# A change to a kernel

A Trainium2 kernel in Tile for eight cores. Each change is traced through the code before it is run; then its result is given, and at the end why.

## The inputs

From the reference program:

~~~python
kernel_name = 'mk_recurrent_d1_jaxref_r4_2a51d3'
~~~

The reference program's inputs, by name, type and shape, before any split over the cores:

~~~text
L0_attn_x: bfloat16 [8, 512, 512]
L0_attn_Wq: bfloat16 [512, 256]
L0_attn_Wk: bfloat16 [512, 256]
L0_attn_Wkg1: bfloat16 [512, 16]
L0_attn_Wkg2: bfloat16 [16, 256]
L0_attn_bkg2: bfloat16 [256]
L0_attn_Wv: bfloat16 [512, 512]
L0_attn_Wg: bfloat16 [512, 512]
L0_attn_bg: bfloat16 [512]
L0_attn_Wo: bfloat16 [512, 512]
L0_attn_ln1_w: bfloat16 [512]
L0_attn_ln2_w: bfloat16 [512]
L0_attn_W1: bfloat16 [512, 1408]
L0_attn_W3: bfloat16 [512, 1408]
L0_attn_W2: bfloat16 [1408, 512]
L0_ffn_U: bfloat16 [8, 512, 64]
L0_ffn_V: bfloat16 [8, 64, 512]
L0_ffn_W1: bfloat16 [512, 512]
L0_ffn_b1: bfloat16 [512]
L0_ffn_W2: bfloat16 [512, 8]
L0_ffn_b2: bfloat16 [8]
~~~

## The kernel

This version passes the check below. Lines that stand in the diff are not repeated here, as marked.

~~~python
import math
import concourse.bass as bass
import concourse.tile as tile
from concourse import mybir
from concourse.replica_groups import get_cc_xor_peer_info
BF = mybir.dt.bfloat16
F32 = mybir.dt.float32
ACT = mybir.ActivationFunctionType
ALU = mybir.AluOpType
AX = mybir.AxisListType
EPS = 1e-5
ET = mybir.EngineType
def input_shard_spec():
    return {"L0_attn_x": (("core_a", "core_b", "hbm"), None, None)}
def kernel(tc, ins, outs):
    nc = tc.nc
    ins = {k: v[tuple(slice(None) for _ in v.shape)] for k, v in ins.items()}
    out = outs[0]
    x = ins["L0_attn_x"]
    pe, act, dve, pool, sp = nc.tensor, nc.scalar, nc.vector, nc.gpsimd, nc.sync
# ... lines 21 to 36 stand in the diff
    xs = sb.tile([128, 4, 512], BF, name="xs")
    xr = x[0].rearrange("(a p) d -> a p d", p=128)
    for a, e in enumerate((sp, act, sp, act)):
        e.dma_start(out=xs[:, a, :], in_=xr[a])
    def wload(eng, key, k, n):
        t = sb.tile([128, k, n], BF, name="w_" + key)
        eng.dma_start(out=t[:], in_=ins[key].rearrange("(k p) n -> p k n", p=128))
        return t
# ... lines 45 to 61 stand in the diff
    w2 = wload(sp, "L0_attn_W2", 11, 512)
    def const(shape, name, dt=BF):
        return sb.tile(shape, dt, name=name)
    cbias = const([128, 5], "cbias", F32)
    for i, val in enumerate((EPS, EPS * EPS, 1.0, math.log(32 ** -0.5), 0.0)):
        pool.memset(cbias[:, i:i + 1], val)
    pvb = sb.tile([128, 18], BF, name="pvb")
    off = {}
    o = 0
    for key, k in (("L0_attn_ln1_w", 4), ("L0_attn_bkg2", 2), ("L0_ffn_b1", 4), ("L0_attn_bg", 4), ("L0_attn_ln2_w", 4)):
        off[key] = o
        o += k
    def load_vec(key, k):
        pool.dma_start(out=pvb[:, off[key]:off[key] + k], in_=ins[key].rearrange("(k p) -> p k", p=128))
    def pvec(key, i, n=1):
        return pvb[:, off[key] + i:off[key] + i + n]
    ident = const([128, 128], "ident")
    pool.memset(ident[:], 0.0)
    pool.affine_select(out=ident[:], in_=ident[:], compare_op=ALU.not_equal, fill=1.0, base=0,
# ... lines 81 to 86 stand in the diff
                           pattern=[[-step, nb], [0, width]], channel_multiplier=1)
        pool.affine_select(out=t, in_=t, compare_op=ALU.is_ge, fill=0.0, base=step - 1,
                           pattern=[[step, nb], [0, width]], channel_multiplier=-1)
    bk16 = const([128, 8, 32], "bk16")
    band(bk16[:], 1.0, 8, 16, 32)
    tmask = const([128, 2, 128], "tmask")
    for hh in range(2):
        pool.tensor_copy(out=tmask[0:64, hh, :], in_=bk16[0:64, 0:4, :].rearrange("p a b -> p (a b)"))
        pool.tensor_copy(out=tmask[64:128, hh, :], in_=bk16[64:128, 4:8, :].rearrange("p a b -> p (a b)"))
    pmask = const([128, 2], "pmask", F32)
    pm4 = const([128, 4, 2], "pm4", F32)
    pool.tensor_copy(out=pm4[:], in_=bk16[:, :, 0].rearrange("p (a b) -> p a b", b=2))
    pool.tensor_tensor(out=pm4[:, 0:2], in0=pm4[:, 0:2], in1=pm4[:, 2:4], op=ALU.add)
    pool.tensor_tensor(out=pmask[:], in0=pm4[:, 0], in1=pm4[:, 1], op=ALU.add)
    cau = const([128, 128], "cau")
    pool.memset(cau[:], 1.0)
    pool.affine_select(out=cau[:], in_=cau[:], compare_op=ALU.is_ge, fill=0.0, base=0,
                       pattern=[[1, 128]], channel_multiplier=-1)
    causal = const([128, 64], "causal")
    pool.tensor_copy(out=causal[0:64, :], in_=cau[0:64, 0:64])
    pool.tensor_copy(out=causal[64:128, :], in_=cau[64:128, 64:128])
    load_vec("L0_ffn_b1", 4)
    b2b = sb.tile([128, 8], BF, name="b2b")
    pool.dma_start(out=b2b[:], in_=ins["L0_ffn_b2"].partition_broadcast(128))
    load_vec("L0_attn_bg", 4)
    load_vec("L0_attn_ln2_w", 4)
    wsum = sb.tile([128, 4, 16, 16], F32, name="wsum", tag="tA")
    wvv = wv[:].rearrange("p k (h d) -> p k h d", d=32)
    pool.tensor_tensor(out=wsum[:], in0=wvv[:, :, :, 0:16], in1=wvv[:, :, :, 16:32], op=ALU.add)
    for n in (8, 4, 2, 1):
        pool.tensor_tensor(out=wsum[:, :, :, 0:n], in0=wsum[:, :, :, 0:n], in1=wsum[:, :, :, n:2 * n], op=ALU.add)
    pool.tensor_scalar(out=wsum[:, :, :, 0:1], in0=wsum[:, :, :, 0:1], scalar1=1.0 / 32, scalar2=None, op0=ALU.mult)
    for k in range(4):
        pool.tensor_tensor(out=wvv[:, k], in0=wvv[:, k], in1=wsum[:, k, :, 0:1].to_broadcast([128, 16, 32]), op=ALU.subtract)
    nhalf = const([128, 4], "nhalf", F32)
    pool.memset(nhalf[:], -0.5)
    bd32 = const([128, 4, 32], "bd32")
    band(bd32[:], 1.0 / 32.0, 4, 32, 32)
    jsel = const([128, 4, 16], "jsel")
    pool.memset(jsel[:], 0.0)
    for g in range(4):
        pool.tensor_copy(out=jsel[:, g, 4 * g:4 * g + 4], in_=bd32[:, :, 0])
    rsel = const([16, 4, 128], "rsel")
    band(rsel[:].rearrange("p g (a b) -> p (g a) b", b=32), 1.0, 16, 1, 32)
    sel8 = const([8, 4, 128], "sel8")
    band(sel8[:].rearrange("p g (a b) -> p (g a) b", b=64), 1.0, 8, 1, 64)
    recv = sb.tile([128, 7, 2048], BF, name="recv")
    fin = sb.tile([128, 4, 512], BF, name="fin", tag="tM")
    units = [(0, 0, 512), (1, 0, 512), (2, 0, 512), (3, 0, 256), (3, 256, 256)]
    with tc.collective(replica_groups=[list(range(8))], shared_outs=[recv[:]], sems=len(units)) as cc:
        compute(locals())
        recv4 = recv[:].rearrange("p r (a d) -> p r a d", a=4)
        for arm in tc.SwitchCoreId([ET.Pool, ET.SP], n=128):
            rank = arm.logical % 8
            if rank == 0:
                cc.wait_entry_barrier(synchronizes=[recv[:]])
            for u, (a, c0, cn) in enumerate(units):
                cs = slice(c0, c0 + cn)
                if rank:
                    info = get_cc_xor_peer_info(arm.logical, rank)
                    cc.remote_dma(recv4[:, rank - 1, a, cs], fin[:, a, cs], remote_sem=cc.sems[u],
                                  pid=info.peer_pid, routing_id=info.peer_routing_id, dma_engine_mask=info.peer_dma_mask)
                else:
                    inc = sum(bin(get_cc_xor_peer_info(arm.logical ^ r, r).peer_dma_mask).count("1") for r in range(1, 8))
                    sp.dma_start(out=out[0, a * 128:a * 128 + 128, cs], in_=fin[:, a, cs])
# ... lines 152 to 170 stand in the diff
            dve.bn_stats(out=st[:, a, :], in_=xs[:, a, :])
            dve.bn_aggr(out=mv[:, a, :], in_=st[:, a, :])
        s = slice(2 * half, 2 * half + 2)
# ... lines 174 to 214 stand in the diff
    G = sb.tile([128, 2, 512], F32, name="G", tag="tG")
    D = sb.tile([128, 2, 512], F32, name="D", tag="tD")
    Gv = G[:].rearrange("p h (c t) -> p h c t", t=64)
    Dv = D[:].rearrange("p h (c t) -> p h c t", t=64)
    eq = sb.tile([128, 2, 512], BF, name="eq")
    ek = sb.tile([128, 2, 512], BF, name="ek")
    dc = sb.tile([128, 2, 7], F32, name="dc")
    zs = []
    for hh in range(2):
        z = psb([128, 512], F32, "z")
        pe.matmul(z[:], lhsT=wkg2[:, hh * 128:hh * 128 + 128], rhs=g1s[:], start=True, stop=True)
        zs.append(z)
# ... lines 227 to 324 stand in the diff
                for par in range(2):
                    slot = al * 4 + hh * 2 + par
                    for e in range(2):
                        tsl = slice(a * 128 + e * 64, a * 128 + e * 64 + 64)
                        for rg in range(4):
                            r = slice(32 * rg, 32 * rg + 32)
                            pe.matmul(banks[rg][64 * e:64 * e + 64, slot, :], lhsT=kt[r, hh, tsl], rhs=qm[r, hh, par, tsl],
                                      start=True, stop=True, tile_position=(32 * rg, 64 * e))
        return banks
# ... lines 334 to 377 stand in the diff
            if c == 0:
                continue
            for hh in range(2):
                for j in range(2):
                    first = hh == 0 and c in (1, 2)
                    pe.matmul(ob[e][j][:, hh, a, :], lhsT=T[64 * j:64 * j + 64, c, hh, :],
                              rhs=qt[64 * j:64 * j + 64, hh, c * 64:c * 64 + 64],
                              start=first, stop=False, skip_group_check=True)
    for a in range(4):
        for rg in range(4):
            for hh in range(2):
                for par in range(2):
                    head = hh * 8 + rg * 2 + par
                    jg = head % 4
                    pair = (head // 4) % 2
                    slot = (a % 2) * 4 + hh * 2 + par
                    for e in range(2):
                        pe.matmul(ob[e][pair][32 * jg:32 * jg + 32, hh, a, :],
                                  lhsT=v[64 * e:64 * e + 64, a, head * 32:head * 32 + 32],
                                  rhs=A[64 * e:64 * e + 64, a // 2, rg, slot, :],
                                  start=False, stop=True, skip_group_check=True, tile_position=(64 * e, 32 * jg))
    sq = sb.tile([128, 4, 512], BF, name="sq", tag="tS")
    w = sb.tile([128, 4, 512], BF, name="w", tag="tO")
    def perm(t, e, j):
        return t[:].rearrange("p (h j) (a e t) -> p j e h a t", j=2, e=2, t=64)[:, j, e]
    for e in range(2):
# ... lines 404 to 419 stand in the diff
    lnv = sb.tile([16, 512], F32, name="lnv")
# ... lines 421 to 434 stand in the diff
    xn2 = sb.tile([128, 4, 512], BF, name="xn2", tag="tO")
# ... lines 436 to 445 stand in the diff
        for g in range(4):
            pe.matmul(p[:], lhsT=og[:, g, a * 128:a * 128 + 128], rhs=wo[:, g, :], start=g == 0, stop=g == 3)
        dve.tensor_tensor(out=x1[:, a, :], in0=p[:], in1=xn[:, a, :], op=ALU.add)
        junk = rot.tile([128, 512], BF, name="junk")
        act.activation(out=junk[:], in_=x1[:, a, :], func=ACT.Square, scale=512 ** -0.5, accum_out=ms[:, a:a + 1])
    def ln2(a):
        dve.tensor_scalar(out=ms[:, a:a + 1], in0=ms[:, a:a + 1], scalar1=EPS, scalar2=None, op0=ALU.add)
        pool.tensor_tensor(out=r2[:, a:a + 1], in0=ms[:, a:a + 1], in1=nhalf[:, 0:1], op=ALU.pow)
    def ln2_apply(a):
# ... lines 455 to 513 stand in the diff
~~~

## The check

Each version is built for the chip and then run in the instruction-level simulator with its race detector on. The run must end, and the outputs must be finite and agree with the reference within bounds. A version can fail by a data race, a semaphore race, a deadlock, NaN or inf, wrong values, a read of memory that it has not written, or a refusal by the build. The simulator fills memory that was never written with NaN and refuses most reads of bytes that still belong to an earlier tile. Tile gives a tile its slot at its first write; tiles of one tag take their slots in the order in which the code first writes them, while other ready work may be reordered; a deadlock over slots is found when the kernel is built. The race detector takes semaphore waits and drains, with what follows from them, as order. Queue order serves between TensorE's matmuls and transposes, except in the row-tile case below; on another engine it does not order a compute instruction's write after an earlier compute instruction's read, whatever the distance. It also counts as data races, when nothing orders them, two engines on one PSUM bank and 32-partition quadrant, reads included; two matmuls from different row tiles of one tiling mode into one bank and quadrant; and two Pool instructions in which different Q7 cores both read or both write the same 16 partitions, the cores being counted from each operand's start partition. A wait on an engine's compute instruction covers its earlier compute instructions. Most reads of SBUF or PSUM bytes last written under another tensor's name are refused, padding included.

## Change 1, to the kernel above

~~~diff
--- before.py
+++ after.py
@@ -21,16 +21,21 @@
     with (
         tc.tile_pool(name="sb", bufs=1) as sb,
         tc.tile_pool(name="rot", bufs=2) as rot,
-        tc.tile_pool(name="ps", bufs=4, space=bass.MemoryType.PSUM) as ps,
+        tc.tile_pool(name="ps", bufs=1, space=bass.MemoryType.PSUM) as ps,
     ):
+        nxt = {"a": 0, "b": 0}
+        def bank(i, shape, dt=F32, name="pb"):
+            return ps.tile(shape, dt, name=name, tag="bank%d" % i)
         def psa(shape, dt=F32, name="pa"):
-            return ps.tile(shape, dt, name=name, tag="a")
+            nxt["a"] += 1
+            return bank((nxt["a"] - 1) % 4, shape, dt, name)
         def psb(shape, dt=F32, name="pb"):
-            return ps.tile(shape, dt, name=name, tag="b")
+            nxt["b"] += 1
+            return bank(4 + (nxt["b"] - 1) % 4, shape, dt, name)
         eng = {ET.PE, ET.Activation, ET.DVE, ET.Pool, ET.SP}
         with tc.manual_schedule(engines=eng):
-            emit(tc, nc, sb, rot, psa, psb, ins, out)
-def emit(tc, nc, sb, rot, psa, psb, ins, out):
+            emit(tc, nc, sb, rot, psa, psb, bank, nxt, ins, out)
+def emit(tc, nc, sb, rot, psa, psb, bank, nxt, ins, out):
     pe, act, dve, pool, sp = nc.tensor, nc.scalar, nc.vector, nc.gpsimd, nc.sync
     x = ins["L0_attn_x"]
     act.preload_act_table_set("natural_log_exp_and_others")
@@ -45,17 +50,16 @@
     wkg1 = wload(sp, "L0_attn_Wkg1", 4, 16)
     wkg2 = sb.tile([16, 256], BF, name="wkg2")
     sp.dma_start(out=wkg2[:], in_=ins["L0_attn_Wkg2"])
+    vn = sb.tile([128, 4, 512], BF, name="vn", tag="tO")
+    sp.dma_start(out=vn[:], in_=ins["L0_ffn_V"].rearrange("(a b) r d -> (b r) a d", b=2))
     wk = wload(sp, "L0_attn_Wk", 4, 256)
     wq = wload(sp, "L0_attn_Wq", 4, 256)
     wv = wload(sp, "L0_attn_Wv", 4, 512)
     wf1 = wload(sp, "L0_ffn_W1", 4, 512)
     wf2 = wload(sp, "L0_ffn_W2", 4, 8)
     wg = wload(sp, "L0_attn_Wg", 4, 512)
-    vn = sb.tile([128, 4, 512], BF, name="vn", tag="tO")
-    sp.dma_start(out=vn[:], in_=ins["L0_ffn_V"].rearrange("(a b) r d -> (b r) a d", b=2))
-    un = sb.tile([128, 4, 8, 64], BF, name="un", tag="tS")
-    for a in range(4):
-        sp.dma_start(out=un[:, a], in_=ins["L0_ffn_U"][:, a * 128:(a + 1) * 128, :].rearrange("k p r -> p k r"))
+    un = sb.tile([128, 8, 4, 64], BF, name="un", tag="tS")
+    sp.dma_start(out=un[:], in_=ins["L0_ffn_U"].rearrange("k (p a) r -> p k a r", a=4))
     wo = wload(sp, "L0_attn_Wo", 4, 512)
     w1 = wload(sp, "L0_attn_W1", 4, 1408)
     w3 = wload(sp, "L0_attn_W3", 4, 1408)
@@ -81,6 +85,8 @@
                        pattern=[[-1, 128]], channel_multiplier=1)
     load_vec("L0_attn_ln1_w", 4)
     load_vec("L0_attn_bkg2", 2)
+    lnw = const([128, 4], "lnw", F32)
+    pool.tensor_copy(out=lnw[:], in_=pvec("L0_attn_ln1_w", 0, 4))
     def band(t, val, nb, step, width):
         pool.memset(t, val)
         pool.affine_select(out=t, in_=t, compare_op=ALU.is_ge, fill=0.0, base=0,
@@ -152,19 +158,29 @@
                     cc.wait_inc(cc.sems[u], inc, acquire=[recv4[:, :, a, cs]])
                     sp.dma_start(out=out[1:8, a * 128:a * 128 + 128, cs].rearrange("r p d -> p r d"), in_=recv4[:, :, a, cs])
 def compute(env):
-    (nc, tc, sb, rot, psa, psb, pvec, units, fin) = (env[k] for k in "nc tc sb rot psa psb pvec units fin".split())
+    (nc, tc, sb, rot, psa, psb, bank, pvec, units, fin) = (env[k] for k in "nc tc sb rot psa psb bank pvec units fin".split())
     (xs, wkg1, wkg2, wk, wq, wv, wf1, wf2, wg, vn, un, wo, w1, w3, w2) = (
         env[k] for k in "xs wkg1 wkg2 wk wq wv wf1 wf2 wg vn un wo w1 w3 w2".split())
-    (cbias, ident, tmask, pmask, causal, b2b, nhalf, jsel, rsel, sel8) = (
-        env[k] for k in "cbias ident tmask pmask causal b2b nhalf jsel rsel sel8".split())
+    (cbias, ident, tmask, pmask, causal, b2b, nhalf, jsel, rsel, sel8, lnw) = (
+        env[k] for k in "cbias ident tmask pmask causal b2b nhalf jsel rsel sel8 lnw".split())
     pe, act, dve, pool, sp = nc.tensor, nc.scalar, nc.vector, nc.gpsimd, nc.sync
+    def proj(p, w, m, src):
+        for k in range(4):
+            pe.matmul(p[:], lhsT=w[:, k, m * 128:m * 128 + 128], rhs=src[:, k, :], start=k == 0, stop=k == 3)
+        return p
+    vT = sb.tile([128, 4, 512], BF, name="vT")
+    uT = sb.tile([128, 4, 512], BF, name="uT", tag="tD")
+    def vT_tr(d):
+        p = psa([128, 512], BF, "ptv")
+        for a in range(4):
+            pe.transpose(p[:, a * 128:a * 128 + 128], vn[:, a, d * 128:d * 128 + 128], ident[:])
+        return p
     xn = sb.tile([128, 4, 512], BF, name="xn")
     hn = sb.tile([128, 4, 512], BF, name="hn", tag="tH")
     xnT = sb.tile([128, 4, 512], BF, name="xnT")
     hT = sb.tile([128, 4, 512], BF, name="hT")
     mv = sb.tile([128, 4, 2], F32, name="mv")
     rr = sb.tile([128, 4, 2], F32, name="rr")
-    nm = sb.tile([128, 4], F32, name="nm")
     st = sb.tile([128, 4, 6], F32, name="st")
     def ln_stats(half):
         for a in (2 * half, 2 * half + 1):
@@ -174,41 +190,39 @@
         act.activation(out=rr[:, s, 0], in_=mv[:, s, 1], func=ACT.Ln, bias=cbias[:, 0:1], scale=1.0)
         act.activation(out=rr[:, s, 1], in_=mv[:, s, 1], func=ACT.Ln, bias=cbias[:, 1:2], scale=1.0 + EPS)
         act.activation(out=rr[:, s, :], in_=rr[:, s, :], func=ACT.Exp, scale=-0.5)
-    def ln_apply(half):
-        s = slice(2 * half, 2 * half + 2)
-        for a in (2 * half, 2 * half + 1):
-            dve.tensor_scalar(out=hn[:, a, :], in0=xs[:, a, :], scalar1=mv[:, a, 0:1], scalar2=rr[:, a, 1:2],
-                              op0=ALU.subtract, op1=ALU.mult)
-        dve.scalar_tensor_tensor(out=nm[:, s], in0=mv[:, s, 0], scalar=-1.0, in1=rr[:, s, 0], op0=ALU.mult, op1=ALU.mult)
-        for a in (2 * half, 2 * half + 1):
-            act.activation(out=xn[:, a, :], in_=xs[:, a, :], func=ACT.Identity, bias=nm[:, a:a + 1], scale=rr[:, a, 0:1])
+    def normed(dst, a, i):
+        dve.tensor_scalar(out=dst[:, a, :], in0=xs[:, a, :], scalar1=mv[:, a, 0:1], scalar2=rr[:, a, i:i + 1],
+                          op0=ALU.subtract, op1=ALU.mult)
     def tr_half(src, half, name):
         pt = psb([128, 4, 256], BF, name)
         for b in range(2):
             for k in range(4):
                 pe.transpose(pt[:, k, b * 128:b * 128 + 128], src[:, 2 * half + b, k * 128:k * 128 + 128], ident[:])
         return pt
-    def hT_evac(pt, half):
-        hsl = slice(half * 256, half * 256 + 256)
-        dve.tensor_tensor(out=hT[:, :, hsl], in0=pt[:], in1=pvec("L0_attn_ln1_w", 0, 4).unsqueeze(2).to_broadcast([128, 4, 256]),
-                          op=ALU.mult)
+    HS = [slice(0, 256), slice(256, 512)]
+    pv_ = [vT_tr(0), vT_tr(1)]
     ln_stats(0)
+    act.copy(out=vT[:, 0, :], in_=pv_[0][:])
     ln_stats(1)
-    ln_apply(0)
+    act.copy(out=vT[:, 1, :], in_=pv_[1][:])
+    for a in range(4):
+        normed(hn, a, 1)
     pt = tr_half(hn, 0, "pth")
-    ln_apply(1)
-    hT_evac(pt, 0)
+    for k in range(4):
+        act.activation(out=hT[:, k, HS[0]], in_=pt[:, k, :], func=ACT.Copy, scale=lnw[:, k:k + 1])
+    pv_ = [vT_tr(2), vT_tr(3)]
     pt = tr_half(hn, 1, "pth")
-    hT_evac(pt, 1)
+    for k in range(4):
+        dve.tensor_scalar(out=hT[:, k, HS[1]], in0=pt[:, k, :], scalar1=lnw[:, k:k + 1], scalar2=None, op0=ALU.mult)
+    act.copy(out=vT[:, 2, :], in_=pv_[0][:])
+    act.copy(out=vT[:, 3, :], in_=pv_[1][:])
     g1 = psb([16, 512], F32, "g1")
     for k in range(4):
         pe.matmul(g1[:], lhsT=wkg1[:, k, :], rhs=hT[:, k, :], start=k == 0, stop=k == 3)
     g1s = sb.tile([16, 512], BF, name="g1s")
     act.copy(out=g1s[:], in_=g1[:])
-    def proj(p, w, m, src):
-        for k in range(4):
-            pe.matmul(p[:], lhsT=w[:, k, m * 128:m * 128 + 128], rhs=src[:, k, :], start=k == 0, stop=k == 3)
-        return p
+    for a in range(4):
+        normed(xn, a, 0)
     pk = [proj(psa([128, 512], F32, "pk0"), wk, 0, hT), None]
     az = sb.tile([128, 2, 512], F32, name="az", tag="tZ")
     mz = sb.tile([128, 2, 512], F32, name="mz", tag="tM")
@@ -227,98 +241,68 @@
     for hh in range(2):
         bz = pvec("L0_attn_bkg2", hh)
         act.activation(out=az[:, hh, :], in_=zs[hh][:], func=ACT.Abs, bias=bz, scale=1.0)
-        dve.tensor_scalar(out=mz[:, hh, :], in0=zs[hh][:], scalar1=bz, scalar2=0.0, op0=ALU.add, op1=ALU.min)
         act.activation(out=az[:, hh, :], in_=az[:, hh, :], func=ACT.Exp, scale=-1.0)
         act.activation(out=az[:, hh, :], in_=az[:, hh, :], func=ACT.Ln, bias=cbias[:, 2:3], scale=1.0)
+    pt = tr_half(xn, 0, "ptx")
+    dve.tensor_copy(out=xnT[:, :, HS[0]], in_=pt[:])
+    for hh in range(2):
+        dve.tensor_scalar(out=mz[:, hh, :], in0=zs[hh][:], scalar1=pvec("L0_attn_bkg2", hh), scalar2=0.0, op0=ALU.add, op1=ALU.min)
+    pk[1] = proj(psa([128, 512], F32, "pk1"), wk, 1, hT)
+    pt = tr_half(xn, 1, "ptx")
+    dve.tensor_copy(out=xnT[:, :, HS[1]], in_=pt[:])
+    pq = [proj(psa([128, 512], F32, "pq"), wq, hh, hT) for hh in range(2)]
     for hh in range(2):
         dve.tensor_tensor_scan(out=G[:, hh, :], data0=mz[:, hh, :], data1=az[:, hh, :], initial=0.0,
                                op0=ALU.add, op1=ALU.subtract)
         dve.tensor_tensor(out=Dv[:, hh], in0=Gv[:, hh], in1=Gv[:, hh, :, 31:32].to_broadcast([128, 8, 64]), op=ALU.subtract)
         dve.tensor_scalar(out=D[:, hh, :], in0=D[:, hh, :], scalar1=640.0, scalar2=-640.0, op0=ALU.min, op1=ALU.max)
     dve.tensor_tensor(out=dc[:], in0=Gv[:, :, 1:8, 31], in1=Gv[:, :, 0:7, 31], op=ALU.subtract)
-    pk[1] = proj(psa([128, 512], F32, "pk1"), wk, 1, hT)
-    pq = [proj(psa([128, 512], F32, "pq"), wq, hh, hT) for hh in range(2)]
-    for half in range(2):
-        pt = tr_half(xn, half, "ptx")
-        act.copy(out=xnT[:, :, half * 256:half * 256 + 256], in_=pt[:])
     hf = sb.tile([128, 4, 512], BF, name="hf")
-    def ffn_h(m):
-        p = proj(psb([128, 512], F32, "pf"), wf1, m, xnT)
-        act.activation(out=hf[:, m, :], in_=p[:], func=ACT.Relu, bias=pvec("L0_ffn_b1", m), scale=1.0)
-    ffn_h(0)
-    act.activation(out=ek[:, 0, :], in_=D[:, 0, :], func=ACT.Exp, scale=-1.0 / 16, bias=cbias[:, 3:4])
-    ffn_h(1)
-    act.activation(out=ek[:, 1, :], in_=D[:, 1, :], func=ACT.Exp, scale=-1.0 / 16, bias=cbias[:, 3:4])
-    ffn_h(2)
-    act.activation(out=eq[:, 0, :], in_=D[:, 0, :], func=ACT.Exp, scale=1.0 / 16)
-    act.activation(out=eq[:, 1, :], in_=D[:, 1, :], func=ACT.Exp, scale=1.0 / 16)
-    act.activation(out=dc[:], in_=dc[:], func=ACT.Exp, scale=1.0 / 16)
-    ffn_h(3)
+    pf = []
+    def ffn_mm(m):
+        pf.append(proj(psb([128, 512], F32, "pf"), wf1, m, xnT))
+    def ffn_act(m):
+        act.activation(out=hf[:, m, :], in_=pf[m][:], func=ACT.Relu, bias=pvec("L0_ffn_b1", m), scale=1.0)
+    def e_k(hh):
+        act.activation(out=ek[:, hh, :], in_=D[:, hh, :], func=ACT.Exp, scale=-1.0 / 16, bias=cbias[:, 3:4])
+    def e_q(hh):
+        act.activation(out=eq[:, hh, :], in_=D[:, hh, :], func=ACT.Exp, scale=1.0 / 16)
     kt = sb.tile([128, 2, 512], BF, name="kt")
     qt = sb.tile([128, 2, 512], BF, name="qt")
     qm = sb.tile([128, 2, 2, 512], BF, name="qm")
-    for hh in range(2):
-        dve.tensor_tensor(out=kt[:, hh, :], in0=pk[hh][:], in1=ek[:, hh, :], op=ALU.mult)
-    for hh in range(2):
-        dve.tensor_tensor(out=qt[:, hh, :], in0=pq[hh][:], in1=eq[:, hh, :], op=ALU.mult)
     v = sb.tile([128, 4, 512], BF, name="v")
-    for a in range(4):
+    def qm0(hh):
+        dve.tensor_scalar(out=qm[:, hh, 0, :], in0=qt[:, hh, :], scalar1=pmask[:, 0:1], scalar2=None, op0=ALU.mult)
+    def qm1(hh):
+        act.activation(out=qm[:, hh, 1, :], in_=qt[:, hh, :], func=ACT.Copy, scale=pmask[:, 1:2])
+    def v_mm(a):
         p = psb([128, 512], F32, "pv")
         for k in range(4):
             pe.matmul(p[:], lhsT=hT[:, k, a * 128:a * 128 + 128], rhs=wv[:, k, :], start=k == 0, stop=k == 3)
+        return p
+    def v_ev(a, p):
         act.copy(out=v[:, a, :], in_=p[:])
+    for m in range(4):
+        ffn_mm(m)
+    e_k(0)
+    e_q(0)
+    ffn_act(0)
+    e_k(1)
+    e_q(1)
+    act.activation(out=dc[:], in_=dc[:], func=ACT.Exp, scale=1.0 / 16)
     for hh in range(2):
-        dve.tensor_scalar(out=qm[:, hh, 0, :], in0=qt[:, hh, :], scalar1=pmask[:, 0:1], scalar2=None, op0=ALU.mult)
-        act.activation(out=qm[:, hh, 1, :], in_=qt[:, hh, :], func=ACT.Copy, scale=pmask[:, 1:2])
-    lg = psb([128, 4, 8], F32, "plg")
-    for a in range(4):
-        for m in range(4):
-            pe.matmul(lg[:, a, :], lhsT=hf[:, m, a * 128:a * 128 + 128], rhs=wf2[:, m, :], start=m == 0, stop=m == 3)
-    ktk = sb.tile([128, 4, 256], BF, name="ktk")
-    pt = psb([128, 4, 256], BF, "ptk")
-    for a in range(4):
-        for hh in range(2):
-            pe.transpose(pt[:, a, hh * 128:hh * 128 + 128], kt[:, hh, a * 128:a * 128 + 128], ident[:])
-    dve.tensor_copy(out=ktk[:], in_=pt[:])
-    lgs = sb.tile([128, 4, 8], F32, name="lgs")
-    sm = sb.tile([128, 4, 1], F32, name="sm")
-    al_ = sb.tile([128, 4, 8], BF, name="al_")
-    dve.tensor_tensor(out=lgs[:], in0=lg[:], in1=b2b[:].unsqueeze(1).to_broadcast([128, 4, 8]), op=ALU.add)
-    dve.tensor_reduce(out=sm[:, :, 0], in_=lgs[:], axis=AX.X, op=ALU.max)
-    dve.tensor_tensor(out=lgs[:], in0=lgs[:], in1=sm[:].to_broadcast([128, 4, 8]), op=ALU.subtract)
-    act.activation(out=lgs[:], in_=lgs[:], func=ACT.Exp)
-    act.preload_act_table_set("silu_and_others")
-    ups = [[None, None], [None, None]]
-    for ah in range(2):
-        for e in range(2):
-            ups[e][ah] = psb([128, 2, 2, 128], F32, "pu")
-            for al in range(2):
-                a = 2 * ah + al
-                if 2 * a + e == 7:
-                    continue
-                for hh in range(2):
-                    for j in range(2):
-                        g = 2 * hh + j
-                        pe.matmul(ups[e][ah][64 * j:64 * j + 64, al, hh, :],
-                                  lhsT=ktk[64 * e:64 * e + 64, a, g * 64:g * 64 + 64],
-                                  rhs=v[64 * e:64 * e + 64, a, g * 128:g * 128 + 128], start=True, stop=True)
+        dve.tensor_tensor(out=kt[:, hh, :], in0=pk[hh][:], in1=ek[:, hh, :], op=ALU.mult)
+        dve.tensor_tensor(out=qt[:, hh, :], in0=pq[hh][:], in1=eq[:, hh, :], op=ALU.mult)
+        qm0(hh)
+    ffn_act(1)
+    ffn_act(2)
+    qm1(0)
+    qm1(1)
+    ffn_act(3)
+    A = sb.tile([128, 2, 4, 8, 64], BF, name="A", tag="tA")
     T = sb.tile([128, 8, 2, 128], BF, name="T")
-    def U(c):
-        return ups[c % 2][c // 4][:, (c // 2) % 2]
-    chain = {"P": U(0)}
-    def chain_step(c):
-        X = rot.tile([128, 2, 128], F32, name="X")
-        dve.tensor_tensor(out=X[:], in0=chain["P"], in1=dc[:, :, c:c + 1].to_broadcast([128, 2, 128]), op=ALU.mult)
-        pool.tensor_tensor(out=T[:, c + 1], in0=X[:], in1=tmask[:], op=ALU.mult)
-        return X
-    def chain_add(c, X):
-        if c < 6:
-            P = rot.tile([128, 2, 128], F32, name="P")
-            dve.tensor_tensor(out=P[:], in0=X[:], in1=U(c + 1), op=ALU.add)
-            chain["P"] = P[:]
-    A = sb.tile([128, 2, 4, 8, 64], BF, name="A", tag="tA")
     def scores(half):
-        banks = [psa([128, 8, 64], F32, "psc") for _ in range(4)]
+        banks = [bank(i, [128, 8, 64], F32, "psc") for i in range(4)]
         for al in range(2):
             a = 2 * half + al
             for hh in range(2):
@@ -334,44 +318,102 @@
     def A_evac(half, rg, banks):
         dve.tensor_tensor(out=A[:, half, rg], in0=banks[rg][:],
                           in1=causal[:].unsqueeze(1).to_broadcast([128, 8, 64]), op=ALU.mult)
+    ktk = sb.tile([128, 4, 256], BF, name="ktk")
+    p0 = v_mm(0)
+    v_ev(0, p0)
+    p1 = v_mm(1)
+    v_ev(1, p1)
+    pt = bank(6, [128, 4, 256], BF, "ptk")
+    for a in range(4):
+        for hh in range(2):
+            pe.transpose(pt[:, a, hh * 128:hh * 128 + 128], kt[:, hh, a * 128:a * 128 + 128], ident[:])
+    dve.tensor_copy(out=ktk[:], in_=pt[:])
     banks = scores(0)
-    for c in range(4):
-        X = chain_step(c)
-        A_evac(0, c, banks)
-        chain_add(c, X)
-    dve.tensor_reduce(out=sm[:, :, 0], in_=lgs[:], axis=AX.X, op=ALU.add)
-    dve.reciprocal(out=sm[:], in_=sm[:])
-    dve.tensor_tensor(out=al_[:], in0=lgs[:], in1=sm[:].to_broadcast([128, 4, 8]), op=ALU.mult)
+    env["nxt"]["b"] = 3
+    p2 = v_mm(2)
+    v_ev(2, p2)
+    p3 = v_mm(3)
+    v_ev(3, p3)
+    for rg in range(4):
+        A_evac(0, rg, banks)
+    lg = bank(5, [128, 4, 8], F32, "plg")
+    for a in range(4):
+        for m in range(4):
+            pe.matmul(lg[:, a, :], lhsT=hf[:, m, a * 128:a * 128 + 128], rhs=wf2[:, m, :], start=m == 0, stop=m == 3)
+    lgs = sb.tile([128, 4, 8], F32, name="lgs")
+    sm = sb.tile([128, 4, 1], F32, name="sm")
+    al_ = sb.tile([128, 4, 8], BF, name="al_")
+    dve.tensor_tensor(out=lgs[:], in0=lg[:], in1=b2b[:].unsqueeze(1).to_broadcast([128, 4, 8]), op=ALU.add)
+    dve.tensor_reduce(out=sm[:, :, 0], in_=lgs[:], axis=AX.X, op=ALU.max)
+    dve.tensor_tensor(out=lgs[:], in0=lgs[:], in1=sm[:].to_broadcast([128, 4, 8]), op=ALU.subtract)
+    act.activation(out=lgs[:], in_=lgs[:], func=ACT.Exp)
+    act.preload_act_table_set("silu_and_others")
+    ups = [[None, None], [None, None]]
+    for ah in range(2):
+        for e in range(2):
+            ups[e][ah] = bank((6, 4, 7, 5)[2 * ah + e], [128, 2, 2, 128], F32, "pu")
+            for al in range(2):
+                a = 2 * ah + al
+                if 2 * a + e == 7:
+                    continue
+                for hh in range(2):
+                    for j in range(2):
+                        g = 2 * hh + j
+                        pe.matmul(ups[e][ah][64 * j:64 * j + 64, al, hh, :],
+                                  lhsT=ktk[64 * e:64 * e + 64, a, g * 64:g * 64 + 64],
+                                  rhs=v[64 * e:64 * e + 64, a, g * 128:g * 128 + 128], start=True, stop=True)
+    def U(c):
+        return ups[c % 2][c // 4][:, (c // 2) % 2]
+    def chain_X(c, P):
+        X = rot.tile([128, 2, 128], F32, name="X")
+        dve.tensor_tensor(out=X[:], in0=P, in1=dc[:, :, c:c + 1].to_broadcast([128, 2, 128]), op=ALU.mult)
+        pool.tensor_tensor(out=T[:, c + 1], in0=X[:], in1=tmask[:], op=ALU.mult)
+        return X
+    def chain_P(c, X):
+        P = rot.tile([128, 2, 128], F32, name="P")
+        dve.tensor_tensor(out=P[:], in0=X[:], in1=U(c + 1), op=ALU.add)
+        return P[:]
+    soft = [lambda: dve.tensor_reduce(out=sm[:, :, 0], in_=lgs[:], axis=AX.X, op=ALU.add),
+            lambda: dve.reciprocal(out=sm[:], in_=sm[:]),
+            lambda: dve.tensor_tensor(out=al_[:], in0=lgs[:], in1=sm[:].to_broadcast([128, 4, 8]), op=ALU.mult)]
+    Pc = U(0)
+    for c in range(7):
+        X = chain_X(c, Pc)
+        if soft:
+            soft.pop(0)()
+        if c < 6:
+            Pc = chain_P(c, X)
+    env["nxt"]["a"] = 0
     sg = sb.tile([128, 4, 512], BF, name="sg", tag="tG")
     for g in range(4):
         p = proj(psa([128, 512], F32, "pg"), wg, g, hT)
         act.activation(out=sg[:, g, :], in_=p[:], func=ACT.Silu, bias=pvec("L0_attn_bg", g), scale=1.0)
     act.preload_act_table_set("natural_log_exp_and_others")
     banks = scores(1)
-    for c in range(4, 7):
-        X = chain_step(c)
-        A_evac(1, c - 4, banks)
-        chain_add(c, X)
-    A_evac(1, 3, banks)
-    pat = psa([8, 512], BF, "pat")
+    for rg in range(4):
+        A_evac(1, rg, banks)
+    pat = bank(6, [8, 512], BF, "pat")
     for a in range(4):
         pe.transpose(pat[:, a * 128:a * 128 + 128], al_[:, a, :], ident[:])
     alT = sb.tile([8, 512], BF, name="alT")
     act.copy(out=alT[:], in_=pat[:])
-    vT = sb.tile([128, 4, 512], BF, name="vT", tag="tZ")
-    uT = sb.tile([128, 4, 512], BF, name="uT", tag="tD")
-    unv = un[:].rearrange("p a k r -> p a (k r)")
-    for d in range(4):
-        p = psa([128, 512], BF, "ptv")
+    unv = un[:].rearrange("p (q k) a r -> p q a k r", k=2)
+    for q in range(4):
+        p = bank((4, 6, 7, 5)[q], [128, 4, 128], BF, "ptu")
         for a in range(4):
-            pe.transpose(p[:, a * 128:a * 128 + 128], vn[:, a, d * 128:d * 128 + 128], ident[:])
-        act.copy(out=vT[:, d, :], in_=p[:])
-    for q in range(4):
-        p = psa([128, 512], BF, "ptu")
-        for a in range(4):
-            pe.transpose(p[:, a * 128:a * 128 + 128], unv[:, a, q * 128:q * 128 + 128], ident[:])
-        act.copy(out=uT[:, q, :], in_=p[:])
-    ob = [[psb([128, 2, 4, 64], F32, "po") for _ in range(2)] for _ in range(2)]
+            pe.transpose(p[:, a, :], unv[:, q, a], ident[:])
+        act.copy(out=uT[:, q, :].rearrange("p (j a) -> p a j", a=4), in_=p[:])
+    vxs = sb.tile([128, 4, 512], BF, name="vxs", tag="tH")
+    env["nxt"]["b"] = 0
+    def vx(q):
+        pab = psb([128, 512], F32, "pab")
+        pe.matmul(pab[:], lhsT=sel8[:, q, :], rhs=alT[:], start=True, stop=True)
+        ab = rot.tile([128, 512], BF, name="ab")
+        act.copy(out=ab[:], in_=pab[:])
+        p = proj(psb([128, 512], F32, "pvx"), vT, q, xnT)
+        dve.tensor_tensor(out=vxs[:, q, :], in0=p[:], in1=ab[:], op=ALU.mult)
+    vx(0)
+    ob = [[bank(2 * e + j, [128, 2, 4, 64], F32, "po") for j in range(2)] for e in range(2)]
     for a in range(4):
         for e in range(2):
             c = 2 * a + e
@@ -404,16 +446,9 @@
         for j in range(2):
             act.activation(out=perm(sq, e, j), in_=ob[e][j][:], func=ACT.Square)
             dve.tensor_tensor(out=perm(w, e, j), in0=ob[e][j][:], in1=perm(sg, e, j), op=ALU.mult)
-    vxs = sb.tile([128, 4, 512], BF, name="vxs", tag="tH")
-    def vx(q):
-        pab = psa([128, 512], F32, "pab")
-        pe.matmul(pab[:], lhsT=sel8[:, q, :], rhs=alT[:], start=True, stop=True)
-        ab = rot.tile([128, 512], BF, name="ab")
-        act.copy(out=ab[:], in_=pab[:])
-        p = proj(psa([128, 512], F32, "pvx"), vT, q, xnT)
-        dve.tensor_tensor(out=vxs[:, q, :], in0=p[:], in1=ab[:], op=ALU.mult)
-    vx(0)
     vx(1)
+    vx(2)
+    env["nxt"]["a"] = 0
     pvar = psa([16, 512], F32, "pvar")
     for g in range(4):
         pe.matmul(pvar[:], lhsT=jsel[:, g, :], rhs=sq[:, g, :], start=g == 0, stop=g == 3)
@@ -421,14 +456,8 @@
     rstd = sb.tile([16, 512], BF, name="rstd")
     act.activation(out=lnv[:], in_=pvar[:], func=ACT.Ln, bias=cbias[0:16, 0:1], scale=1.0)
     act.activation(out=rstd[:], in_=lnv[:], func=ACT.Exp, scale=-0.5)
-    vx(2)
     vx(3)
     act.preload_act_table_set("silu_and_others")
-    og = sb.tile([128, 4, 512], BF, name="og", tag="tZ")
-    for g in range(4):
-        p = psa([128, 512], F32, "prb")
-        pe.matmul(p[:], lhsT=rsel[:, g, :], rhs=rstd[:], start=True, stop=True)
-        dve.tensor_tensor(out=og[:, g, :], in0=p[:], in1=w[:, g, :], op=ALU.mult)
     gff = sb.tile([128, 4, 512], BF, name="gff", tag="tG")
     ccx = sb.tile([128, 4, 512], F32, name="ccx", tag="tA")
     x1 = sb.tile([128, 4, 512], F32, name="x1")
@@ -436,10 +465,12 @@
     h2T = sb.tile([128, 4, 512], BF, name="h2T", tag="tS")
     ms = sb.tile([128, 4], F32, name="ms")
     r2 = sb.tile([128, 4], F32, name="r2")
-    def u_out(a):
-        p = psa([128, 512], F32, "puo")
+    def u_mm(a):
+        p = psb([128, 512], F32, "puo")
         for q in range(4):
             pe.matmul(p[:], lhsT=vxs[:, q, a * 128:a * 128 + 128], rhs=uT[:, q, :], start=q == 0, stop=q == 3)
+        return p
+    def u_act(a, p):
         act.activation(out=gff[:, a, :], in_=p[:], func=ACT.Silu)
     def wo_out(a):
         p = psb([128, 512], F32, "pwo")
@@ -455,59 +486,53 @@
         dve.tensor_scalar(out=xn2[:, a, :], in0=x1[:, a, :], scalar1=r2[:, a:a + 1], scalar2=None, op0=ALU.mult)
     def h2_half(half):
         pt = tr_half(xn2, half, "pt2")
-        dve.tensor_tensor(out=h2T[:, :, half * 256:half * 256 + 256], in0=pt[:],
+        dve.tensor_tensor(out=h2T[:, :, HS[half]], in0=pt[:],
                           in1=pvec("L0_attn_ln2_w", 0, 4).unsqueeze(2).to_broadcast([128, 4, 256]), op=ALU.mult)
-    hm = sb.tile([128, 11, 512], BF, name="hm")
-    def mlp_mm(p, wt, m, sl):
-        for k in range(4):
-            pe.matmul(p[:, sl], lhsT=wt[:, k, m * 128:m * 128 + 128], rhs=h2T[:, k, sl], start=k == 0, stop=k == 3)
-    def mlp_act(p1, p3, m, sl):
-        s1 = rot.tile([128, 512], BF, name="s1")
-        act.activation(out=s1[:, sl], in_=p1[:, sl], func=ACT.Silu)
-        dve.tensor_tensor(out=hm[:, m, sl], in0=p3[:, sl], in1=s1[:, sl], op=ALU.mult)
-    H = [slice(0, 256), slice(256, 512), slice(0, 512)]
-    u_out(0)
-    u_out(1)
+    og = sb.tile([128, 4, 512], BF, name="og", tag="tZ")
+    for g in range(4):
+        p = psa([128, 512], F32, "prb")
+        pe.matmul(p[:], lhsT=rsel[:, g, :], rhs=rstd[:], start=True, stop=True)
+        dve.tensor_tensor(out=og[:, g, :], in0=p[:], in1=w[:, g, :], op=ALU.mult)
+    u_act(0, u_mm(0))
+    u_act(1, u_mm(1))
     wo_out(0)
     wo_out(1)
     ln2(0)
-    wo_out(2)
     ln2(1)
     ln2_apply(0)
     ln2_apply(1)
+    wo_out(2)
     wo_out(3)
+    u_act(2, u_mm(2))
+    u_act(3, u_mm(3))
+    h2_half(0)
     ln2(2)
-    u_out(2)
     ln2(3)
-    u_out(3)
-    h2_half(0)
     ln2_apply(2)
     ln2_apply(3)
     for a in range(4):
         pool.tensor_tensor(out=ccx[:, a, :], in0=x1[:, a, :], in1=gff[:, a, :], op=ALU.mult)
         pool.tensor_tensor(out=ccx[:, a, :], in0=ccx[:, a, :], in1=xs[:, a, :], op=ALU.add)
-    early = []
-    for m in range(2):
-        p1, p3 = psa([128, 512], F32, "pw1"), psa([128, 512], F32, "pw3")
-        mlp_mm(p1, w1, m, H[0])
-        mlp_mm(p3, w3, m, H[0])
-        early.append((p1, p3))
-    h2_half(1)
-    for m in range(2):
-        p1, p3 = early[m]
-        mlp_mm(p1, w1, m, H[1])
-        mlp_mm(p3, w3, m, H[1])
-        mlp_act(p1, p3, m, H[2])
-    for m in range(2, 11):
-        p1, p3 = psa([128, 512], F32, "pw1"), psa([128, 512], F32, "pw3")
-        mlp_mm(p1, w1, m, H[2])
-        mlp_mm(p3, w3, m, H[2])
-        mlp_act(p1, p3, m, H[2])
-    for a, c0, cn in units:
-        cs = slice(c0, c0 + cn)
-        p = psb([128, 512], F32, "pw2")
+    hm = sb.tile([128, 11, 512], BF, name="hm")
+    for half in range(2):
+        hs = HS[half]
         for m in range(11):
-            pe.matmul(p[:, 0:cn], lhsT=hm[:, m, a * 128:a * 128 + 128], rhs=w2[:, m, cs], start=m == 0, stop=m == 10)
-        y = rot.tile([128, 512], F32, name="y")
-        dve.tensor_tensor(out=y[:, 0:cn], in0=p[:, 0:cn], in1=gff[:, a, cs], op=ALU.mult)
-        dve.tensor_tensor(out=fin[:, a, cs], in0=y[:, 0:cn], in1=ccx[:, a, cs], op=ALU.add)
+            if half == 0 and m == 2:
+                h2_half(1)
+            p = psa([128, 2, 256], F32, "pw13")
+            for i, wt in enumerate((w1, w3)):
+                for k in range(4):
+                    pe.matmul(p[:, i, :], lhsT=wt[:, k, m * 128:m * 128 + 128], rhs=h2T[:, k, hs], start=k == 0, stop=k == 3)
+            s1 = rot.tile([128, 256], BF, name="s1")
+            act.activation(out=s1[:], in_=p[:, 0, :], func=ACT.Silu)
+            dve.tensor_tensor(out=hm[:, m, hs], in0=p[:, 1, :], in1=s1[:], op=ALU.mult)
+        for a, c0, cn in units:
+            if a // 2 != half:
+                continue
+            cs = slice(c0, c0 + cn)
+            p = psb([128, 512], F32, "pw2")
+            for m in range(11):
+                pe.matmul(p[:, 0:cn], lhsT=hm[:, m, a * 128:a * 128 + 128], rhs=w2[:, m, cs], start=m == 0, stop=m == 10)
+            y = rot.tile([128, 512], F32, name="y")
+            dve.tensor_tensor(out=y[:, 0:cn], in0=p[:, 0:cn], in1=gff[:, a, cs], op=ALU.mult)
+            dve.tensor_tensor(out=fin[:, a, cs], in0=y[:, 0:cn], in1=ccx[:, a, cs], op=ALU.add)
~~~

### Trace

1. Hunks in order.
 - Pool: `ps` goes from tags a/b with `bufs=4` to eight tags `bank0`..`bank7` with `bufs=1`, driven by `nxt`.
 - Loads: `vn` is issued earlier. `un` becomes [128,8,4,64], loaded by one DMA.
 - `lnw`: new F32 [128,4].
 - Compute head: `vT` leaves tag tZ for its own slot, its transposes move to the front, and `nm` goes. `hT` is evacuated by ACT and DVE with `lnw`.
 - Middle: order of mz, xnT, pq, ffn, qm, v, scores and chain.
 - Tail: `ptu`, `vx` before `ob`, `og` later, and an MLP split into halves with one bank holding both w1 and w3 results.

2. Banks up to the first scores. With one slot per tag, a bank's next tile may be written only once every reader of the old tile is done, so it is enough that each reader stands earlier in the code.
 - psa: ptv0/1 in banks 0/1, ptv2/3 in 2/3, pk0 in 0, pk1 in 1, pq in 2 and 3. All four `act.copy(out=vT...` lines precede pk0.
 - psb: pth 4, pth 5, g1 6, z0 7, z1 4, ptx 5, ptx 6, then pf 7, 4, 5, 6. Bank 7 needs z0's Abs and `mz`; both stand before `ffn_mm(0)`. Bank 4 needs z1's two reads, also earlier.
 No reader lies behind its overwriter.

3. Middle banks. `v_mm(0)` is psb count 11, so bank 7 (pf0, read by `ffn_act(0)`), and `v_mm(1)` is bank 4 (pf1). `bank(6...)` for ptk follows `ffn_act(3)`. Scores(0) takes banks 0..3 after `kt` and `qt` read pk and pq. `env["nxt"]["b"] = 3` sends v2 to bank 7 and v3 to bank 4, whose earlier tiles `v_ev(0)` and `v_ev(1)` have drained. lg in bank 5 follows `ffn_act(2)`. For ups, `(6, 4, 7, 5)[2 * ah + e]` gives ups[0][0]=6 after ktk, ups[1][0]=4 after v3, ups[0][1]=7 after v2, ups[1][1]=5 after lg's add. All are closed by earlier reads.

4. Late banks. pg reuses 0..3 after the four `A_evac(0, ...)`; scores(1) follows the four Silu reads. pat in 6 follows U(0) and U(2). ptu uses 4 (U1, U3 read), 6 (alT copied), 7 (U4, U6) and 5 (U5). With b=0, vx(0) takes 4 and 5, after ptu 0 and 3 are copied. ob takes 0..3 after `A_evac(1, ...)`. vx(1) takes 6 and 7, vx(2) 4 and 5, vx(3) 6 and 7. pvar takes 0 after Square and the w product; prb takes 1, 2, 3, 0, the last after lnv. Then u0=4, u1=5, wo0..3=6, 7, 4, 5, u2=6, u3=7, pt2=4. Each predecessor is read by an earlier line.

5. Does a cross-engine cycle appear in engine order? PE before scores(0) needs kt and qm; qm1 sits on ACT before v_ev(0), and needs qt from DVE, which needs e_q, issued earlier on ACT. PE's pat needs `al_`, popped inside the chain at c=2. The chain needs ups, issued earlier on PE. No back edge appears.

6. SBUF tags. tO: vn, w, xn2; vn's last read is now `vT_tr(3)`, and w's is og, before `ln2_apply(0)`. tD: `uT = sb.tile(...)` is called before D, but D is written first; D's readers e_k and e_q precede the ptu copies. tZ: az, then og after the scan. tS: un, sq, h2T; un is last read by ptu, before Square. tA, tG, tH and tM keep their order.

7. Space, in bytes per partition, sizes rounded up to 32.
 - Loads with xs, tO and tS: 67264. Constants including pvb, b2b, lnw: 4352. recv: 28672. tM: 4096. tA: 8192.
 - xn, tH, xnT, hT: 16384. mv, rr, st: 160. tZ, tG, tD: 12288. g1s: 1024. eq, ek, dc: 4160.
 - hf: 4096. kt, qt, qm, v: 12288. ktk: 2048. lgs, sm, al_: 224. T: 4096. alT: 1024. vT: 4096.
 - lnv, rstd: 3072. x1: 8192. ms, r2: 64. hm: 11264.
 - rot: X, P, ab and junk 2048 each, s1 1024, y 4096, so 13312.
 The sum is 210368. The Trainium skill's SBUF page gives about 208 KiB usable, 212992. It fits with about 2,500 left.

8. Does the new `un` layout give the right uT? `"k (p a) r -> p k a r"` puts U[k, 4p+a, r] at un[p,k,a,r]; a and r are adjacent at the source, so runs are 256 elements. `unv[:, q, a]` is [128,2,64] with steps 256 and 1; the transpose gives row k*64+r and column p. The copy through `"p (j a) -> p a j"` writes column 4j+a, which is d. Rows agree with vxs, whose q block holds experts 2q and 2q+1. The operand has a two-dimensional free pattern; dim 0 still steps one row, and nothing printed makes it illegal. Whether the builder limits a transpose input to one free dim is not shown.

9. `pw13`: group i=0 ends with stop before i=1 starts in the same bank. The Trainium skill's PSUM page says the first matmul clears bits over the bank, not data, so half 0 survives. ACT reads `p[:, 0, :]` and DVE reads `p[:, 1, :]` of one bank; DVE also needs `s1`, so they cannot meet. hm columns 0:256 serve units a=0,1, and 256:512 serve a=2,3. h2_half(1) comes at m=2 of half 0, after `ln2_apply(3)`, so it is ready for half 1.

10. Row tiles. scores sends row tile 32rg to bank rg only; ups and the v·A products send 64e to ups[e] and ob[e]; T products send 64j to ob[e][j]. The last split differs from the v·A one: ob[e][pair] receives rows 64j first and 64e later. Those lines and the two products' relative order are unaltered; the T products into ob[0][1] use row tile 64 with a 128-wide output, the later ones a 32-wide one, which is another tiling mode.

11. Values. lnw is copied by Pool after its DMA and is F32, legal as ACT scale and DVE scalar. `normed(xn, a, 0)` is (x−mean)·rr0, the same as the removed Identity with nm. The chain forms X = P·dc[c], T[c+1] = X·tmask and P = X+U(c+1), as before; T[0] is never read. The one unwritten part of ups, c=7, is not read. Exp runs before the silu preload, and the Ln/Exp of pvar before the second one. `env["nxt"]` reaches the same dict as the psa and psb closures, since `nxt` is an emit argument.

12. Weighing: the riskiest new access is the hand-assigned single-slot banks, closed by steps 2 to 4, where every reader precedes the next writer. The three-dimensional transpose operand and about 2,500 bytes of slack leave a small chance of a build refusal. The forecast is a pass.

Verdict before the run: it passes the check (chance of passing: 80 in 100).

### Result

The version was refused by the build.

~~~text
AssertionError: matmul: the stationary operand (lhsT) lowers to [[2048, 128], [256, 2], [1, 64]], which must be a [K, M] pattern with exactly one free dimension (got 3 dims including the partition dim); slice or rearrange lhsT so its free dims merge (the compiler back end: "RHS AP can only have one free dimension")
~~~

## Trying a fix

The message refuses the stationary operand of a matmul, [[2048, 128], [256, 2], [1, 64]]. A transpose passes its data there. `un` is [128, 8, 4, 64], so a row is 2048 elements and the next expert lies 4*64 = 256 on. `unv[:, q, a]` takes 2 experts of 64 adjacent elements. Since 256 is not 64, the two free dims cannot merge. The change set this off with the new `un` layout and its `unv` view; before, `(k r)` was contiguous. Step 8 left this limit open. The repair must give each transpose one free dim and still put expert k of the pair in rows 64k to 64k+63. Splitting by k does so and keeps the single load with its 256-element runs. The other printed transposes and `lhsT` operands have one free dim.

~~~diff
--- before.py
+++ after.py
@@ -402,5 +402,6 @@
         p = bank((4, 6, 7, 5)[q], [128, 4, 128], BF, "ptu")
         for a in range(4):
-            pe.transpose(p[:, a, :], unv[:, q, a], ident[:])
+            for k in range(2):
+                pe.transpose(p[64 * k:64 * k + 64, a, :], unv[:, q, a, k], ident[:])
         act.copy(out=uT[:, q, :].rearrange("p (j a) -> p a j", a=4), in_=p[:])
     vxs = sb.tile([128, 4, 512], BF, name="vxs", tag="tH")
~~~

`unv[:, q, a, k]` is [128, 64] with step 1, and its transpose fills 64 rows by 128 columns, so both k cover the tile that `act.copy` reads, in the old row order. Both use all 128 input rows, hence one row tile, and only the column tile differs. No space or slot changes. The new risk is a transpose output that starts at partition 64; a later fault hidden by this refusal is also possible. A pass is more likely. Chance of passing: 82 in 100.

The patched version passed the check.

The run confirms that the split transposes build and give right values in the simulator; the patched version was not run on a chip. It cures the fault, since each stationary operand now has one free dimension, and no wait is added by hand. It gives up the 16 transposes of 128 columns for 32 of 64 columns. Another place to mend is the tile, kept as `[128, 4, 8, 64]` and filled by one load through a rearranged view; no run tested that.

## Why change 1 failed

The rule that decides the case comes from the build's message: a stationary operand may have one free dimension, and the data of `pe.transpose` is such an operand. Before the change `"p a k r -> p a (k r)"` merged expert and `r` into one run of 512 elements for each `a`, and each transpose took 128 adjacent ones, so the operand kept the rule.

On a chip. The build refuses this version, so no program exists and nothing reaches a chip.

The trace in hindsight. Step 8 went wrong. It derived the right pattern, "[128,2,64] with steps 256 and 1", then let it pass because "nothing printed makes it illegal", adding that any limit "is not shown". Closing on the absence of a rule was the error. The removed view had merged the two dims before the transpose, a warning that the new view needed the same test. The step's value check stands, and the patched version, which puts the same rows in the same places, bears it out. Step 12 did name this operand as a small chance of a refusal, but ranked the hand-assigned banks above it.

The bank, tag and space steps could not be tested by the refused build. The patched version keeps those lines and passed the check, which agrees with their result.

To carry over. When a tile's layout is reordered, write out the step and count pairs of every slice that becomes a matmul's or transpose's stationary operand, and check that its free dims still merge into one.
